# A change to a kernel

A Trainium2 kernel in Tile for eight cores. Each change is traced through the code before it is run; then its result is given, and at the end why.

## The inputs

From the reference program:

~~~python
kernel_name = 'mk_seq_preln_d1_jaxref_r4_b1bb38'
~~~

The reference program's inputs, by name, type and shape, before any split over the cores:

~~~text
L0_attn_q_x: bfloat16 [4, 2048, 256]
L0_attn_ln1_w: bfloat16 [256]
L0_attn_ln1_b: bfloat16 [256]
L0_attn_wq: bfloat16 [256, 256]
L0_attn_bq: bfloat16 [256]
L0_attn_wk: bfloat16 [256, 256]
L0_attn_bk: bfloat16 [256]
L0_attn_wv: bfloat16 [256, 256]
L0_attn_bv: bfloat16 [256]
L0_attn_wo: bfloat16 [256, 256]
L0_attn_bo: bfloat16 [256]
L0_attn_ln2_w: bfloat16 [256]
L0_attn_ln2_b: bfloat16 [256]
L0_attn_fc_w: bfloat16 [256, 1024]
L0_attn_fc_b: bfloat16 [1024]
L0_attn_proj_w: bfloat16 [1024, 256]
L0_attn_proj_b: bfloat16 [256]
L0_ffn_gate_w: bfloat16 [8, 256]
L0_ffn_gate_b: bfloat16 [8]
L0_ffn_expert_w: bfloat16 [8, 256, 256]
L0_ffn_expert_b: bfloat16 [8, 256]
~~~

## The kernel

This version passes the check below.

~~~python
import numpy as np
import concourse.bass as bass
from concourse import mybir
from concourse.libnrt import PhysicalAddress, get_dma_mask_from_physical, logical_to_physical_core_id
BF = mybir.dt.bfloat16
F32 = mybir.dt.float32
U32 = mybir.dt.uint32
ALU = mybir.AluOpType
ACTF = mybir.ActivationFunctionType
AX = mybir.AxisListType
PE = mybir.EngineType.PE
NB = 4
NR = 8
TOK = 256
EPS = 1e-5
BIG = float(2.0 ** 120)
def input_shard_spec():
    return {"L0_attn_q_x": (None, ("core_a", "core_b", "hbm"), None)}
def _pattern():
    pat = np.zeros((128, 2, 8), np.float32)
    for p in range(128):
        b = p % 32 - 16
        if 0 <= b < 8:
            pat[p, 1, b] = 1.0
            pat[p, 0, :] = -BIG
            pat[p, 0, b] = 0.0
    return pat
def kernel(tc, ins, outs):
    nc = tc.nc
    g = {k.replace("L0_", ""): v for k, v in ins.items()}
    x_d = g["attn_q_x"]
    out_d = outs[0]
    V, S, P, T = nc.vector, nc.scalar, nc.gpsimd, nc.tensor
    ident_d = nc.inline_tensor(np.eye(128, dtype=np.float32), name="ident_c")
    pat_d = nc.inline_tensor(_pattern().reshape(128, 16), name="pat_c")
    fT_dram = [nc.dram_tensor(f"fT_s{b}", [4, 128, TOK], BF) for b in range(NB)]
    v_dram = [nc.dram_tensor(f"v_s{b}", [16, 8, 32, 17], BF) for b in range(NB)]
    a_dram = [nc.dram_tensor(f"a_s{b}", [16, 8, 32, 16], BF) for b in range(NB)]
    with (
        tc.sbuf_pool(name="const", bufs=1) as cp,
        tc.sbuf_pool(name="work", bufs=3) as wp,
        tc.sbuf_pool(name="keep", bufs=1) as kp,
        tc.psum_pool(name="ps", bufs=8) as pp,
    ):
        def psum(dt=F32):
            return pp.tile([128, 512 if dt == F32 else 1024], dt, name="ps", tag="ps")
        Y = nc.sync
        xs = [kp.tile([128, 2, 256], BF, name=f"x{b}") for b in range(NB)]
        def load_x(b):
            Y.dma_start(out=xs[b][:], in_=x_d[b, :, :].rearrange("(p t) d -> p t d", t=2))
        identf = cp.tile([128, 128], F32, name="identf")
        pat32 = cp.tile([128, 2, 8], F32, name="pat32")
        wq_s = cp.tile([128, 2, 3, 256], BF, name="wqkv_raw")
        def col(eng, name, k):
            t = cp.tile([128, k], BF, name=name + "_col")
            eng.dma_start(out=t[:], in_=g[name][:].rearrange("(k p) -> p k", p=128))
            return t
        wo = cp.tile([128, 2, 256], BF, name="wo")
        bo = cp.tile([128, 256], BF, name="bo")
        brow = cp.tile([1, 3, 256], BF, name="brow")
        pb_bc = cp.tile([128, 256], BF, name="pb_bc")
        def wload(eng, i, n):
            eng.dma_start(out=wq_s[:, :, i, :], in_=g["attn_" + n][:, :].rearrange("(k p) n -> p k n", p=128))
        load_x(0)
        ln1w = col(Y, "attn_ln1_w", 2)
        S.dma_start(out=identf[:], in_=ident_d[:, :])
        wload(S, 0, "wq")
        load_x(1)
        wload(S, 1, "wk")
        Y.dma_start(out=pat32[:], in_=pat_d[:, :].rearrange("p (a b) -> p a b", a=2))
        ln1b = col(S, "attn_ln1_b", 2)
        load_x(2)
        wload(S, 2, "wv")
        load_x(3)
        for i, n in enumerate(("bq", "bk", "bv")):
            Y.dma_start(out=brow[:, i, :], in_=g["attn_" + n][:].unsqueeze(0))
        fc_raw = cp.tile([128, 2, 1024], BF, name="fc_raw")
        pj = cp.tile([128, 8, 256], BF, name="pj")
        ew = cp.tile([128, 8, 2, 256], BF, name="ew_raw")
        gw = cp.tile([8, 256], BF, name="gw")
        gb = cp.tile([1, 8], BF, name="gb")
        eb = cp.tile([128, 8, 256], BF, name="eb")
        vecs = {}
        def mid_loads():
            Y.dma_start(out=wo[:], in_=g["attn_wo"][:, :].rearrange("(k p) n -> p k n", p=128))
            Y.dma_start(out=bo[0:1, :], in_=g["attn_bo"][:].unsqueeze(0))
            Y.dma_start(out=fc_raw[:], in_=g["attn_fc_w"][:, :].rearrange("(k p) n -> p k n", p=128))
        def late_loads():
            Y.dma_start(out=pj[:], in_=g["attn_proj_w"][:, :].rearrange("(k p) n -> p k n", p=128))
            Y.dma_start(out=ew[:], in_=g["ffn_expert_w"][:, :, :].rearrange("e (k p) d -> p e k d", p=128))
            Y.dma_start(out=pb_bc[:], in_=g["attn_proj_b"][:].partition_broadcast(128))
            vecs["ln2w"] = col(Y, "attn_ln2_w", 2)
            vecs["ln2b"] = col(Y, "attn_ln2_b", 2)
            vecs["fcb"] = col(Y, "attn_fc_b", 8)
            Y.dma_start(out=eb[0:1], in_=g["ffn_expert_b"][:, :].unsqueeze(0))
            Y.dma_start(out=gw[:], in_=g["ffn_gate_w"][:, :])
            Y.dma_start(out=gb[:], in_=g["ffn_gate_b"][:].unsqueeze(0))
        neg1 = cp.tile([128, 1], F32, name="neg1")
        V.memset(neg1[:], -1.0)
        warm = cp.tile([128, 1], F32, name="warm")
        S.activation(out=warm[:], in_=neg1[:], func=ACTF.Exp)
        zero = cp.tile([128, 256], BF, name="zero")
        V.memset(zero[:], 0.0)
        ps = psum()
        for _ in range(26):
            T.matmul(ps[:, 0:256], lhsT=zero[:, 0:128], rhs=zero[:], start=True, stop=True)
        expo = cp.tile([128, 4], F32, name="expo")
        V.memset(expo[:, 0:2], -0.5)
        V.memset(expo[:, 2:4], 0.5)
        ones_row = cp.tile([128, 256], BF, name="ones_row")
        V.memset(ones_row[:], 0.0)
        V.memset(ones_row[0:1, :], 1.0)
        ones32 = cp.tile([1, 128], F32, name="ones32")
        V.memset(ones32[:], 1.0)
        V.memset(bo[:], 0.0)
        brow2 = cp.tile([128, 3, 256], BF, name="brow2")
        V.memset(brow2[:], 0.0)
        pat = cp.tile([128, 2, 8], BF, name="pat")
        ident = cp.tile([128, 128], BF, name="ident")
        ln1w32 = cp.tile([128, 2], F32, name="ln1w32")
        QK = [kp.tile([128, 2, 16, 64], BF, name=f"QK{b}") for b in range(NB)]
        vs = [kp.tile([128, 16, 2, 17], BF, name=f"v{b}") for b in range(NB)]
        def fill_pattern(b, eng):
            for i in range(2):
                eng.tensor_copy(
                    out=QK[b][:, i, :, :].rearrange("p h (n a) -> p h n a", n=8),
                    in_=pat[:, i, :].unsqueeze(1).unsqueeze(3).to_broadcast([128, 16, 8, 8]),
                )
            eng.memset(vs[b][:, :, :, 16:17], 1.0)
        wqkv = cp.tile([128, 2, 3, 256], BF, name="wqkv")
        def scale_w(i):
            for k in range(2):
                if i < 1:
                    V.tensor_scalar(out=wqkv[:, k, i], in0=wq_s[:, k, i], scalar1=ln1w32[:, k : k + 1], scalar2=None, op0=ALU.mult)
                else:
                    S.activation(out=wqkv[:, k, i], in_=wq_s[:, k, i], func=ACTF.Copy, scale=ln1w32[:, k : k + 1])
        def brows():
            for i in range(3):
                ps = psum()
                T.matmul(ps[0:1, 0:256], lhsT=ln1b[:, 0:1], rhs=wq_s[:, 0, i, :], start=True, stop=False)
                T.matmul(ps[0:1, 0:256], lhsT=ln1b[:, 1:2], rhs=wq_s[:, 1, i, :], start=False, stop=True)
                V.scalar_tensor_tensor(
                    out=brow2[0:1, i, :], in0=ps[0:1, 0:256], scalar=1.0 if i < 2 else 0.0, in1=brow[:, i, :],
                    op0=ALU.add, op1=ALU.add)
        fcw = cp.tile([128, 2, 1024], BF, name="fcw")
        fcb2 = cp.tile([128, 8], F32, name="fcb2")
        ewT = cp.tile([128, 2, 8, 256], BF, name="ewT")
        gwT = cp.tile([128, 2, 8], F32, name="gwT")
        gb256 = cp.tile([1, 8], F32, name="gb256")
        ln2w32 = cp.tile([128, 2], F32, name="ln2w32")
        def setup_fc():
            V.tensor_copy(out=ln2w32[:], in_=vecs["ln2w"][:])
            for k in range(2):
                V.tensor_scalar(out=fcw[:, k], in0=fc_raw[:, k], scalar1=ln2w32[:, k : k + 1], scalar2=None, op0=ALU.mult)
            ps = psum()
            for m in range(8):
                for k in range(2):
                    T.matmul(ps[:, m : m + 1], lhsT=fc_raw[:, k, m * 128 : (m + 1) * 128], rhs=vecs["ln2b"][:, k : k + 1],
                             start=(k == 0), stop=(k == 1))
            yield
            V.tensor_tensor(out=fcb2[:], in0=ps[:, 0:8], in1=vecs["fcb"][:], op=ALU.add)
            ps = psum(BF)
            for k in range(2):
                T.transpose(ps[:, k * 8 : (k + 1) * 8], gw[:, k * 128 : (k + 1) * 128], ident[0:8, 0:8])
            yield
            V.tensor_copy(out=gwT[:].rearrange("p k e -> p (k e)"), in_=ps[:, 0:16])
            V.tensor_scalar(out=gb256[:], in0=gb[:], scalar1=float(TOK), scalar2=None, op0=ALU.mult)
        def setup_ew(e2):
            ps = psum(BF)
            pv = ps[:].rearrange("p (e k o) -> p e k o", e=2, k=2)
            for e in range(2):
                for ok in range(2):
                    for dk in range(2):
                        T.transpose(pv[:, e, dk, ok * 128 : (ok + 1) * 128],
                                    ew[:, e2 * 2 + e, ok, dk * 128 : (dk + 1) * 128], ident[:])
                yield
            S.copy(out=ewT[:, :, e2 * 2 : e2 * 2 + 2, :].rearrange("p k e o -> p e k o"), in_=pv)
        def stats(src, tag):
            st = wp.tile([128, 2, 6], F32, name="st", tag=tag + "st")
            mv = wp.tile([128, 2, 2], F32, name="mv", tag=tag + "mv", bufs=4)
            for t in range(2):
                V.bn_stats(out=st[:, t, :], in_=src[:, t, :])
            for t in range(2):
                V.bn_aggr(out=mv[:, t, :], in_=st[:, t, :])
            return mv
        def rstd(mv, tag, two=False):
            n = 2 if two else 1
            u = wp.tile([128, n, 2], F32, name="u", tag=tag + "u")
            r = wp.tile([128, n, 2], F32, name="r", tag=tag, bufs=4)
            if two:
                w = wp.tile([128, 2], F32, name="w", tag=tag + "w")
                V.tensor_scalar(out=u[:, 0, :], in0=mv[:, :, 1], scalar1=1.0 + EPS, scalar2=EPS * EPS, op0=ALU.mult, op1=ALU.add)
                V.tensor_scalar(out=w[:], in0=mv[:, :, 1], scalar1=EPS, scalar2=None, op0=ALU.add)
                V.reciprocal(out=w[:], in_=w[:])
                V.tensor_tensor(out=u[:, 1, :], in0=u[:, 0, :], in1=w[:], op=ALU.mult)
            else:
                V.tensor_scalar(out=u[:, 0, :], in0=mv[:, :, 1], scalar1=EPS, scalar2=None, op0=ALU.add)
            P.tensor_tensor(out=r[:], in0=u[:], in1=expo[:, 0 : 2 * n].rearrange("p (a b) -> p a b", b=2), op=ALU.pow)
            return r
        def apply_ln(src, mv, r, z):
            for t in range(2):
                V.tensor_scalar(out=z[:, t, :], in0=src[:, t, :], scalar1=mv[:, t, 0:1], scalar2=r[:, 0, t : t + 1],
                                op0=ALU.subtract, op1=ALU.mult)
        def transp(zz):
            ps = psum(BF)
            pv = ps[:, 0:512].rearrange("p (k c) -> p k c", k=2)
            for t in range(2):
                for k in range(2):
                    T.transpose(pv[:, k, t * 128 : (t + 1) * 128], zz(t, k), ident[:])
            return pv
        def flat(t):
            return t[:].rearrange("p t n -> p (t n)")
        def batch(b):
            mv, r12 = ln1[b]
            z = wp.tile([128, 2, 256], BF, name="z", tag="z", bufs=4)
            apply_ln(xs[b], mv, r12, z)
            yield
            ps = transp(lambda t, k: z[:, t, k * 128 : (k + 1) * 128])
            yield
            zT = wp.tile([128, 2, 256], BF, name="zT", tag="zT")
            S.copy(out=zT[:], in_=ps)
            yield
            fT = wp.tile([128, 4, 256], BF, name="fT", tag="fT")
            def qk_mm(i):
                ps = psum()
                for m in range(2):
                    o = ps[:, m * 256 : (m + 1) * 256]
                    for k in range(2):
                        T.matmul(o, lhsT=wqkv[:, k, i, m * 128 : (m + 1) * 128],
                                 rhs=zT[:, k, :].rearrange("p (n j g) -> p j n g", n=8, j=4), start=(k == 0), stop=False)
                    T.matmul(o, lhsT=brow2[:, i, m * 128 : (m + 1) * 128], rhs=ones_row[:, 0:256], start=False, stop=True)
                return ps
            def qk_exp(ps):
                e = wp.tile([128, 512], BF, name="e", tag="e")
                S.activation(out=e[:], in_=ps[:], func=ACTF.Exp, bias=neg1[:])
                return e
            def qk_elu(i, e, ps):
                V.scalar_tensor_tensor(out=fT[:, 2 * i : 2 * i + 2, :].rearrange("p m c -> p (m c)"), in0=e[:], scalar=1.0,
                                       in1=ps[:], op0=ALU.min, op1=ALU.max)
            q_ps = qk_mm(0)
            yield
            e0 = qk_exp(q_ps)
            k_ps = qk_mm(1)
            yield
            qk_elu(0, e0, q_ps)
            e1 = qk_exp(k_ps)
            v_ps = psum()
            for t in range(2):
                o = v_ps[:, t * 256 : (t + 1) * 256]
                for k in range(2):
                    T.matmul(o, lhsT=zT[:, k, t * 128 : (t + 1) * 128], rhs=wqkv[:, k, 2, :], start=(k == 0), stop=False)
                T.matmul(o, lhsT=ones_row[:, 0:128], rhs=brow2[:, 2, :], start=False, stop=True)
            yield
            qk_elu(1, e1, k_ps)
            S.copy(out=vs[b][:, :, :, 0:16].rearrange("p h t e -> p t h e"),
                   in_=v_ps[:].rearrange("p (t h e) -> p t h e", t=2, h=16))
            yield
            Y.dma_start(out=fT_dram[b][:, :, :].rearrange("i p c -> p i c"), in_=fT[:])
            Y.dma_start(out=v_dram[b][:].rearrange("h (t n) s e -> (n s) (h t) e", t=2),
                        in_=vs[b][:].rearrange("p h t e -> p (h t) e"))
            for _ in range(DMA_W):
                yield
            for j in range(4):
                Y.dma_start(
                    out=QK[b][32 * j : 32 * j + 16].rearrange("d i h c -> d (i h) c"),
                    in_=fT_dram[b][:, :, j * 64 : (j + 1) * 64].rearrange("i (h d) c -> d (i h) c", d=16))
            Vg = wp.tile([128, 32, 17], BF, name="Vg", tag="Vg")
            Y.dma_start(out=Vg[:], in_=v_dram[b][:].rearrange("h n s e -> (h n) s e"))
            yield
            xr = kp.tile([128, 2, 256], BF, name=f"xr{b}")
            P.tensor_tensor(out=xr[:], in0=xs[b][:], in1=pb_bc[:].unsqueeze(1).to_broadcast([128, 2, 256]), op=ALU.add)
            for _ in range(DMA_W):
                yield
            A = wp.tile([128, 32, 16], BF, name="A", tag="A")
            sps, sms, ops = {}, {}, {}
            def stage1(js, i):
                for j in js:
                    sps[j * 2 + i] = psum()
                for gg in range(4):
                    c0 = i * 4 + gg
                    for j in js:
                        T.matmul(sps[j * 2 + i][:, gg * 128 : (gg + 1) * 128],
                                 lhsT=QK[b][32 * j : 32 * j + 24, 1].rearrange("p h (n a) -> p (h n) a", a=8)[:, :, c0],
                                 rhs=QK[b][32 * j : 32 * j + 24, 0].rearrange("p h (n a) -> p (h n) a", a=8)[:, :, c0], start=True, stop=True,
                                 tile_position=(32 * j, 0))
            def mask(js, i):
                for j in js:
                    u = j * 2 + i
                    sm = sms[u] = wp.tile([128, 512], BF, name="sm", tag="sm", bufs=8)
                    if u in (2, 3, 6):
                        V.tensor_scalar(out=sm[:], in0=sps[u][:], scalar1=0.0, scalar2=None, op0=ALU.max)
                    else:
                        S.activation(out=sm[:], in_=sps[u][:], func=ACTF.Relu)
            def stage2(js, i):
                for j in js:
                    u = j * 2 + i
                    if u // 4 not in ops:
                        ops[u // 4] = psum()
                    for gg in range(4):
                        gi = u * 4 + gg
                        T.matmul(ops[u // 4][:, (gi % 16) * 17 : (gi % 16) * 17 + 17],
                                 lhsT=sms[u][:, gg * 128 : (gg + 1) * 128], rhs=Vg[:, gi, :], start=True, stop=True)
            def norm(hf):
                ov = ops[hf][:, 0 : 16 * 17].rearrange("p (g e) -> p g e", e=17)
                dn = wp.tile([128, 16, 1], F32, name="dn", tag="dn")
                V.tensor_scalar(out=dn[:], in0=ov[:, :, 16:17], scalar1=1e-6, scalar2=None, op0=ALU.add)
                V.reciprocal(out=dn[:], in_=dn[:])
                V.tensor_tensor(out=A[:, hf * 16 : (hf + 1) * 16, :], in0=ov[:, :, 0:16],
                                in1=dn[:].to_broadcast([128, 16, 16]), op=ALU.mult)
            parts = [((0, 1), 0), ((0, 1), 1), ((2, 3), 0), ((2, 3), 1)]
            for i in range(7):
                if i < 4:
                    stage1(*parts[i])
                if 1 <= i < 5:
                    mask(*parts[i - 1])
                if 2 <= i < 6:
                    stage2(*parts[i - 2])
                if i == 4:
                    norm(0)
                if i == 6:
                    norm(1)
                yield
            Y.dma_start(out=a_dram[b][:].rearrange("h n s e -> (h n) s e"), in_=A[:])
            for _ in range(DMA_W):
                yield
            at = wp.tile([128, 2, 256], BF, name="at", tag="at")
            for t in range(2):
                Y.dma_start(out=at[:, t, :].rearrange("p (h e) -> p h e", h=16),
                            in_=a_dram[b][:, 4 * t : 4 * t + 4].rearrange("h n s e -> (n s) h e"))
            for _ in range(DMA_W):
                yield
            ps = transp(lambda t, k: at[:, t, k * 128 : (k + 1) * 128])
            yield
            tT = wp.tile([128, 2, 256], BF, name="tT", tag="tT")
            S.copy(out=tT[:], in_=ps)
            yield
            ps = psum()
            for t in range(2):
                o = ps[:, t * 256 : (t + 1) * 256]
                for k in range(2):
                    T.matmul(o, lhsT=tT[:, k, t * 128 : (t + 1) * 128], rhs=wo[:, k, :], start=(k == 0), stop=False)
                T.matmul(o, lhsT=ones_row[:, 0:128], rhs=bo[:], start=False, stop=True)
            yield
            xp = wp.tile([128, 2, 256], BF, name="xp", tag="xp")
            for t in range(2):
                V.scalar_tensor_tensor(out=xp[:, t, :], in0=z[:, t, :], scalar=r12[:, 1, t : t + 1],
                                       in1=ps[:, t * 256 : (t + 1) * 256], op0=ALU.mult, op1=ALU.add)
            mv = stats(xp, "b")
            r = rstd(mv, "r3")
            xs_ = wp.tile([128, 2, 256], BF, name="xs_", tag="xs_")
            P.tensor_tensor(out=xs_[:], in0=xp[:], in1=xr[:], op=ALU.add)
            yield
            yield
            hz = wp.tile([128, 2, 256], BF, name="hz", tag="hz")
            apply_ln(xp, mv, r, hz)
            yield
            ps = transp(lambda t, k: hz[:, t, k * 128 : (k + 1) * 128])
            yield
            hT = wp.tile([128, 2, 256], BF, name="hT", tag="hT")
            S.copy(out=hT[:], in_=ps)
            yield
            gl = wp.tile([128, 8, 256], BF, name="gl", tag="gl")
            fps = {}
            for m2 in range(5):
                if m2 < 4:
                    ps = fps[m2] = psum()
                    for mm in range(2):
                        m = m2 * 2 + mm
                        for k in range(2):
                            T.matmul(ps[:, mm * 256 : (mm + 1) * 256], lhsT=fcw[:, k, m * 128 : (m + 1) * 128], rhs=hT[:, k, :],
                                     start=(k == 0), stop=(k == 1))
                if m2 >= 1:
                    for mm in range(2):
                        m = m2 * 2 - 2 + mm
                        S.activation(out=gl[:, m, :], in_=fps[m2 - 1][:, mm * 256 : (mm + 1) * 256], func=ACTF.Gelu,
                                     bias=fcb2[:, m : m + 1])
                yield
            ps = psum()
            for t in range(2):
                for m in range(8):
                    T.matmul(ps[:, t * 256 : (t + 1) * 256], lhsT=gl[:, m, t * 128 : (t + 1) * 128], rhs=pj[:, m, :],
                             start=(m == 0), stop=(m == 7))
                yield
            x1 = kp.tile([128, 2, 256], BF, name=f"x1_{b}")
            V.tensor_tensor(out=flat(x1), in0=ps[:], in1=flat(xs_), op=ALU.add)
            mv = stats(x1, "c")
            r = rstd(mv, "r4")
            yield
            yield
            y = wp.tile([128, 2, 256], BF, name="y", tag="y")
            apply_ln(x1, mv, r, y)
            yield
            ps = transp(lambda t, k: y[:, t, k * 128 : (k + 1) * 128])
            yield
            ys = wp.tile([128, 2], F32, name="ys", tag="ys")
            yT = wp.tile([128, 2, 256], BF, name="yT", tag="yT", bufs=4)
            for k in range(2):
                S.activation(out=yT[:, k, :], in_=ps[:, k, :], func=ACTF.Copy, accum_out=ys[:, k : k + 1])
            yield
            ps = psum()
            for k in range(2):
                T.matmul(ps[0:1, 0:8], lhsT=ys[:, k : k + 1], rhs=gwT[:, k, :], start=(k == 0), stop=(k == 1))
            yield
            mine = wp.tile([1, 8], F32, name="mine", tag="mine")
            V.tensor_tensor(out=mine[:], in0=ps[0:1, 0:8], in1=gb256[:], op=ALU.add)
            send_gate(b, mine)
            for _ in range(GATE_W):
                yield
            ps = psum()
            T.matmul(ps[:, 0:64], lhsT=ones32[:], rhs=every[b][:].rearrange("p r e -> p (r e)"), start=True, stop=True)
            yield
            L = wp.tile([128, 8], F32, name="L", tag="L")
            V.tensor_reduce(out=L[:], in_=ps[:, 0:64].rearrange("p (r e) -> p e r", r=8), axis=AX.X, op=ALU.add)
            m8 = wp.tile([128, 8], F32, name="m8", tag="m8")
            V.max(out=m8[:], in_=L[:])
            ix = wp.tile([128, 8], U32, name="ix", tag="ix")
            V.max_index(out=ix[:], in_max=m8[:], in_values=L[:])
            d = wp.tile([128, 1], F32, name="d", tag="d")
            V.tensor_tensor(out=d[:], in0=m8[:, 0:1], in1=m8[:, 1:2], op=ALU.subtract)
            yield
            er = [nc.values_load(ix[0:1, r : r + 1], engines=[PE], min_val=0, max_val=7) for r in range(2)]
            th = wp.tile([128, 1], F32, name="th", tag="th")
            S.activation(out=th[:], in_=d[:], func=ACTF.Tanh, scale=0.5 / 2048.0)
            yield
            gt = wp.tile([128, 2], F32, name="gt", tag="gt")
            V.tensor_scalar(out=gt[:, 0:1], in0=th[:], scalar1=0.5, scalar2=0.5, op0=ALU.mult, op1=ALU.add)
            V.tensor_scalar(out=gt[:, 1:2], in0=th[:], scalar1=-0.5, scalar2=0.5, op0=ALU.mult, op1=ALU.add)
            gps = {}
            acc = x1
            for r in range(3):
                if r < 2:
                    ps = gps[r] = psum()
                    for t in range(2):
                        o = ps[:, t * 256 : (t + 1) * 256]
                        for k in range(2):
                            T.matmul(o, lhsT=yT[:, k, t * 128 : (t + 1) * 128],
                                     rhs=ewT[:, k, bass.ds(er[r], 1), :].rearrange("p e o -> p (e o)"),
                                     start=(k == 0), stop=False)
                        T.matmul(o, lhsT=ones_row[:, 0:128], rhs=eb[:, bass.ds(er[r], 1), :].rearrange("p e o -> p (e o)"),
                                 start=False, stop=True)
                if r >= 1:
                    G = wp.tile([128, 2, 256], BF, name="G", tag="G")
                    S.activation(out=flat(G), in_=gps[r - 1][:], func=ACTF.Gelu)
                    nx = wp.tile([128, 2, 256], BF, name="nx", tag=f"nx{r}")
                    V.scalar_tensor_tensor(out=flat(nx), in0=flat(G), scalar=gt[:, r - 1 : r], in1=flat(acc),
                                           op0=ALU.mult, op1=ALU.add)
                    acc = nx
                yield
            send_out(b, acc)
        def setup():
            yield from setup_fc()
            for e2 in range(4):
                yield from setup_ew(e2)
        DMA_W, GATE_W = 3, 6
        LAG = 7
        ln1 = {}
        def ln1_stats(b):
            mv = stats(xs[b], "a")
            ln1[b] = mv, rstd(mv, "r12", True)
        every = [kp.tile([1, 8, 8], F32, name=f"ev{b}") for b in range(NB)]
        recv = [kp.tile([128, 8, 512], BF, name=f"rc{b}") for b in range(NB)]
        ET = mybir.EngineType
        with (
            tc.collective(replica_groups=[list(range(8))], shared_outs=[e[:] for e in every] + [e[:] for e in recv], sems=8) as cc,
            tc.manual_schedule(engines={ET.PE, ET.Activation, ET.DVE, ET.Pool, ET.SP}),
        ):
            def send_gate(b, mine):
                n = cc.remote_dma_broadcast_einops(every[b][:], mine[:], remote_sem=cc.sems[b], repeat="R p e -> S p R e")
                cc.wait_inc(cc.sems[b], n, acquire=[every[b][:]])
            def phys_of(lg, node):
                return logical_to_physical_core_id(lg, node, trn_type="TRN2")
            def send_out(b, acc):
                cs = cc.sems[4 + b]
                for arm in tc.SwitchCoreId([ET.Pool, ET.SP], n=512):
                    rank = arm.logical % 8
                    phys = [phys_of(arm.logical - rank + r, arm.node_id_4) for r in range(8)]
                    if rank == 0:
                        Y.dma_start(out=out_d[b, 0:TOK, :].rearrange("(p t) d -> p (t d)", p=128), in_=flat(acc))
                        n = sum(bin(get_dma_mask_from_physical(phys[r], phys[0])).count("1") for r in range(1, 8))
                        cc.wait_inc(cs, n, acquire=[recv[b][:]])
                        Y.dma_start(out=out_d[b, TOK:, :].rearrange("(r p t) d -> p r (t d)", r=7, p=128), in_=recv[b][:, 1:8])
                    else:
                        to = PhysicalAddress.from_phys(phys[0])
                        cc.remote_dma(recv[b][:, rank, :], flat(acc), remote_sem=cs, pid=to.pnc, routing_id=to.rid,
                                      dma_engine_mask=get_dma_mask_from_physical(phys[rank], phys[0]))
            V.tensor_copy(out=ident[:], in_=identf[:])
            ln1_stats(0)
            V.tensor_copy(out=ln1w32[:], in_=ln1w[:])
            V.tensor_copy(out=pat[:], in_=pat32[:])
            scale_w(0)
            scale_w(1)
            scale_w(2)
            ln1_stats(1)
            P.memset(eb[:], 0.0)
            mid_loads()
            late_loads()
            fill_pattern(0, P)
            starts = [0, 7, 14, 21]
            work = [(starts[b], batch(b)) for b in range(NB)] + [(22, setup())]
            extra = {0: [brows, lambda: ln1_stats(2)], 2: [lambda: ln1_stats(3), lambda: fill_pattern(1, V)],
                     4: [lambda: fill_pattern(2, P)], 8: [lambda: fill_pattern(3, P)]}
            slot = 0
            while work:
                for start, gen in list(work):
                    if slot >= start and next(gen, 0) == 0:
                        work.remove((start, gen))
                for f in extra.get(slot, ()):
                    f()
                slot += 1
~~~

## The check

Each version is built for the chip and then run in the instruction-level simulator with its race detector on. The run must end, and the outputs must be finite and agree with the reference within bounds. A version can fail by a data race, a semaphore race, a deadlock, NaN or inf, wrong values, a read of memory that it has not written, or a refusal by the build. The simulator fills memory that was never written with NaN and refuses most reads of bytes that still belong to an earlier tile. Tile gives a tile its slot at its first write; tiles of one tag take their slots in the order in which the code first writes them, while other ready work may be reordered; a deadlock over slots is found when the kernel is built. The race detector takes semaphore waits and drains, with what follows from them, as order. Queue order serves between TensorE's matmuls and transposes, except in the row-tile case below; on another engine it does not order a compute instruction's write after an earlier compute instruction's read, whatever the distance. It also counts as data races, when nothing orders them, two engines on one PSUM bank and 32-partition quadrant, reads included; two matmuls from different row tiles of one tiling mode into one bank and quadrant; and two Pool instructions in which different Q7 cores both read or both write the same 16 partitions, the cores being counted from each operand's start partition. A wait on an engine's compute instruction covers its earlier compute instructions. Most reads of SBUF or PSUM bytes last written under another tensor's name are refused, padding included.

## Change 1, to the kernel above

~~~diff
--- before.py
+++ after.py
@@ -148,7 +148,9 @@
         gwT = cp.tile([128, 2, 8], F32, name="gwT")
         gb256 = cp.tile([1, 8], F32, name="gb256")
         ln2w32 = cp.tile([128, 2], F32, name="ln2w32")
+        done = {""}
         def setup_fc():
+            yield dict(DVE=0.85, PE=0.5, ps=2)
             V.tensor_copy(out=ln2w32[:], in_=vecs["ln2w"][:])
             for k in range(2):
                 V.tensor_scalar(out=fcw[:, k], in0=fc_raw[:, k], scalar1=ln2w32[:, k : k + 1], scalar2=None, op0=ALU.mult)
@@ -157,36 +159,79 @@
                 for k in range(2):
                     T.matmul(ps[:, m : m + 1], lhsT=fc_raw[:, k, m * 128 : (m + 1) * 128], rhs=vecs["ln2b"][:, k : k + 1],
                              start=(k == 0), stop=(k == 1))
-            yield
+            yield dict(DVE=0.1, PE=0.1)
             V.tensor_tensor(out=fcb2[:], in0=ps[:, 0:8], in1=vecs["fcb"][:], op=ALU.add)
             ps = psum(BF)
             for k in range(2):
                 T.transpose(ps[:, k * 8 : (k + 1) * 8], gw[:, k * 128 : (k + 1) * 128], ident[0:8, 0:8])
-            yield
+            yield dict(DVE=0.2, free=2)
             V.tensor_copy(out=gwT[:].rearrange("p k e -> p (k e)"), in_=ps[:, 0:16])
             V.tensor_scalar(out=gb256[:], in0=gb[:], scalar1=float(TOK), scalar2=None, op0=ALU.mult)
+            done.add("fc")
         def setup_ew(e2):
+            yield dict(PE=0.25, ps=1)
             ps = psum(BF)
             pv = ps[:].rearrange("p (e k o) -> p e k o", e=2, k=2)
             for e in range(2):
+                if e:
+                    yield dict(PE=0.25)
                 for ok in range(2):
                     for dk in range(2):
                         T.transpose(pv[:, e, dk, ok * 128 : (ok + 1) * 128],
                                     ew[:, e2 * 2 + e, ok, dk * 128 : (dk + 1) * 128], ident[:])
-                yield
+            yield dict(ACT=0.9, free=1)
             S.copy(out=ewT[:, :, e2 * 2 : e2 * 2 + 2, :].rearrange("p k e o -> p e k o"), in_=pv)
-        def stats(src, tag):
+            if e2 == 3:
+                done.add("ew")
+        def interleave(gens):
+            free = dict.fromkeys(("PE", "ACT", "DVE", "POOL", "SP", "DMA"), 0.0)
+            banks = [0.0] * 8
+            jobs = [[t, h, g, next(g), 0] for t, h, g in gens]
+            while jobs:
+                best = None
+                for job in jobs:
+                    ready, h, _, c, _ = job
+                    start = ready
+                    for e in ("PE", "ACT", "DVE", "POOL", "SP"):
+                        if c.get(e, 0):
+                            start = max(start, free[e])
+                    n = c.get("ps", 0)
+                    if n > len(banks) or c.get("need", "") not in done:
+                        continue
+                    if n:
+                        start = max(start, sorted(banks)[n - 1])
+                    if best is None or start + h < best[0] - 1e-9:
+                        best = (start + h, start, job)
+                _, start, job = best
+                ready, h, gen, c, held = job
+                n = c.get("ps", 0)
+                banks.sort()
+                banks[:] = banks[n:]
+                end = start
+                for e in ("PE", "ACT", "DVE", "POOL", "SP"):
+                    if c.get(e, 0):
+                        free[e] = max(free[e], start) + c[e] + 0.03
+                        end = max(end, free[e])
+                    if c.get(e + "a", 0):
+                        free[e] = max(free[e], start) + c[e + "a"]
+                if c.get("dma", 0):
+                    free["DMA"] = max(free["DMA"], start + 1.0) + c["dma"]
+                    end = max(end, free["DMA"] + 1.0)
+                end += c.get("lat", 0.17)
+                banks.extend([end] * c.get("free", 0))
+                job[0] = end
+                job[3] = next(gen, None)
+                if job[3] is None:
+                    jobs.remove(job)
+        def stats(src, tag, _=True, two=False):
+            n = 2 if two else 1
             st = wp.tile([128, 2, 6], F32, name="st", tag=tag + "st")
             mv = wp.tile([128, 2, 2], F32, name="mv", tag=tag + "mv", bufs=4)
+            u = wp.tile([128, n, 2], F32, name="u", tag=tag + "u", bufs=4)
             for t in range(2):
                 V.bn_stats(out=st[:, t, :], in_=src[:, t, :])
             for t in range(2):
                 V.bn_aggr(out=mv[:, t, :], in_=st[:, t, :])
-            return mv
-        def rstd(mv, tag, two=False):
-            n = 2 if two else 1
-            u = wp.tile([128, n, 2], F32, name="u", tag=tag + "u")
-            r = wp.tile([128, n, 2], F32, name="r", tag=tag, bufs=4)
             if two:
                 w = wp.tile([128, 2], F32, name="w", tag=tag + "w")
                 V.tensor_scalar(out=u[:, 0, :], in0=mv[:, :, 1], scalar1=1.0 + EPS, scalar2=EPS * EPS, op0=ALU.mult, op1=ALU.add)
@@ -195,6 +240,10 @@
                 V.tensor_tensor(out=u[:, 1, :], in0=u[:, 0, :], in1=w[:], op=ALU.mult)
             else:
                 V.tensor_scalar(out=u[:, 0, :], in0=mv[:, :, 1], scalar1=EPS, scalar2=None, op0=ALU.add)
+            return mv, u
+        def rpow(u, tag):
+            n = u.shape[1]
+            r = wp.tile([128, n, 2], F32, name="r", tag=tag, bufs=4)
             P.tensor_tensor(out=r[:], in0=u[:], in1=expo[:, 0 : 2 * n].rearrange("p (a b) -> p a b", b=2), op=ALU.pow)
             return r
         def apply_ln(src, mv, r, z):
@@ -212,14 +261,14 @@
             return t[:].rearrange("p t n -> p (t n)")
         def batch(b):
             mv, r12 = ln1[b]
+            yield dict(DVE=0.52)
             z = wp.tile([128, 2, 256], BF, name="z", tag="z", bufs=4)
             apply_ln(xs[b], mv, r12, z)
-            yield
+            yield dict(PE=0.25, ps=1)
             ps = transp(lambda t, k: z[:, t, k * 128 : (k + 1) * 128])
-            yield
+            yield dict(ACT=0.48, free=1)
             zT = wp.tile([128, 2, 256], BF, name="zT", tag="zT")
             S.copy(out=zT[:], in_=ps)
-            yield
             fT = wp.tile([128, 4, 256], BF, name="fT", tag="fT")
             def qk_mm(i):
                 ps = psum()
@@ -237,11 +286,12 @@
             def qk_elu(i, e, ps):
                 V.scalar_tensor_tensor(out=fT[:, 2 * i : 2 * i + 2, :].rearrange("p m c -> p (m c)"), in0=e[:], scalar=1.0,
                                        in1=ps[:], op0=ALU.min, op1=ALU.max)
+            yield dict(PE=0.7, ps=3)
             q_ps = qk_mm(0)
-            yield
+            yield dict(ACT=0.57, PE=0.7)
             e0 = qk_exp(q_ps)
             k_ps = qk_mm(1)
-            yield
+            yield dict(DVE=0.6, ACT=0.57, PE=0.7)
             qk_elu(0, e0, q_ps)
             e1 = qk_exp(k_ps)
             v_ps = psum()
@@ -250,27 +300,23 @@
                 for k in range(2):
                     T.matmul(o, lhsT=zT[:, k, t * 128 : (t + 1) * 128], rhs=wqkv[:, k, 2, :], start=(k == 0), stop=False)
                 T.matmul(o, lhsT=ones_row[:, 0:128], rhs=brow2[:, 2, :], start=False, stop=True)
-            yield
+            yield dict(DVE=0.6, ACT=0.48, free=3)
             qk_elu(1, e1, k_ps)
             S.copy(out=vs[b][:, :, :, 0:16].rearrange("p h t e -> p t h e"),
                    in_=v_ps[:].rearrange("p (t h e) -> p t h e", t=2, h=16))
-            yield
+            yield dict(SP=0.8, dma=2.6)
             Y.dma_start(out=fT_dram[b][:, :, :].rearrange("i p c -> p i c"), in_=fT[:])
             Y.dma_start(out=v_dram[b][:].rearrange("h (t n) s e -> (n s) (h t) e", t=2),
                         in_=vs[b][:].rearrange("p h t e -> p (h t) e"))
-            for _ in range(DMA_W):
-                yield
+            yield dict(SP=1.9, dma=1.9, POOLa=1.1)
             for j in range(4):
                 Y.dma_start(
                     out=QK[b][32 * j : 32 * j + 16].rearrange("d i h c -> d (i h) c"),
                     in_=fT_dram[b][:, :, j * 64 : (j + 1) * 64].rearrange("i (h d) c -> d (i h) c", d=16))
             Vg = wp.tile([128, 32, 17], BF, name="Vg", tag="Vg")
             Y.dma_start(out=Vg[:], in_=v_dram[b][:].rearrange("h n s e -> (h n) s e"))
-            yield
             xr = kp.tile([128, 2, 256], BF, name=f"xr{b}")
             P.tensor_tensor(out=xr[:], in0=xs[b][:], in1=pb_bc[:].unsqueeze(1).to_broadcast([128, 2, 256]), op=ALU.add)
-            for _ in range(DMA_W):
-                yield
             A = wp.tile([128, 32, 16], BF, name="A", tag="A")
             sps, sms, ops = {}, {}, {}
             def stage1(js, i):
@@ -287,7 +333,7 @@
                 for j in js:
                     u = j * 2 + i
                     sm = sms[u] = wp.tile([128, 512], BF, name="sm", tag="sm", bufs=8)
-                    if u in (2, 3, 6):
+                    if j % 2 == 0:
                         V.tensor_scalar(out=sm[:], in0=sps[u][:], scalar1=0.0, scalar2=None, op0=ALU.max)
                     else:
                         S.activation(out=sm[:], in_=sps[u][:], func=ACTF.Relu)
@@ -309,6 +355,17 @@
                                 in1=dn[:].to_broadcast([128, 16, 16]), op=ALU.mult)
             parts = [((0, 1), 0), ((0, 1), 1), ((2, 3), 0), ((2, 3), 1)]
             for i in range(7):
+                c = dict(PE=0.0, ACT=0.0, DVE=0.0, ps=5 * (i == 0), free={4: 3, 6: 2}.get(i, 0))
+                if i < 4:
+                    c["PE"] += 0.35
+                if 1 <= i < 5:
+                    c["ACT"] += 0.48
+                    c["DVE"] += 0.6
+                if 2 <= i < 6:
+                    c["PE"] += 0.5
+                if i in (4, 6):
+                    c["DVE"] += 0.85
+                yield c
                 if i < 4:
                     stage1(*parts[i])
                 if 1 <= i < 5:
@@ -319,49 +376,53 @@
                     norm(0)
                 if i == 6:
                     norm(1)
-                yield
+            yield dict(SP=0.4, dma=0.4)
             Y.dma_start(out=a_dram[b][:].rearrange("h n s e -> (h n) s e"), in_=A[:])
-            for _ in range(DMA_W):
-                yield
+            yield dict(SP=0.8, dma=1.8)
             at = wp.tile([128, 2, 256], BF, name="at", tag="at")
             for t in range(2):
                 Y.dma_start(out=at[:, t, :].rearrange("p (h e) -> p h e", h=16),
                             in_=a_dram[b][:, 4 * t : 4 * t + 4].rearrange("h n s e -> (n s) h e"))
-            for _ in range(DMA_W):
-                yield
+            yield dict(PE=0.25, ps=1)
             ps = transp(lambda t, k: at[:, t, k * 128 : (k + 1) * 128])
-            yield
+            yield dict(ACT=0.48, free=1)
             tT = wp.tile([128, 2, 256], BF, name="tT", tag="tT")
             S.copy(out=tT[:], in_=ps)
-            yield
+            yield dict(PE=0.7, ps=1)
             ps = psum()
             for t in range(2):
                 o = ps[:, t * 256 : (t + 1) * 256]
                 for k in range(2):
                     T.matmul(o, lhsT=tT[:, k, t * 128 : (t + 1) * 128], rhs=wo[:, k, :], start=(k == 0), stop=False)
                 T.matmul(o, lhsT=ones_row[:, 0:128], rhs=bo[:], start=False, stop=True)
-            yield
+            yield dict(DVE=2.0, free=1)
             xp = wp.tile([128, 2, 256], BF, name="xp", tag="xp")
             for t in range(2):
                 V.scalar_tensor_tensor(out=xp[:, t, :], in0=z[:, t, :], scalar=r12[:, 1, t : t + 1],
                                        in1=ps[:, t * 256 : (t + 1) * 256], op0=ALU.mult, op1=ALU.add)
-            mv = stats(xp, "b")
-            r = rstd(mv, "r3")
+            mv, u = stats(xp, "b", True)
+            yield dict(POOL=0.7, POOLa=1.1)
+            r = rpow(u, "r3")
             xs_ = wp.tile([128, 2, 256], BF, name="xs_", tag="xs_")
             P.tensor_tensor(out=xs_[:], in0=xp[:], in1=xr[:], op=ALU.add)
-            yield
-            yield
+            yield dict(DVE=0.52)
             hz = wp.tile([128, 2, 256], BF, name="hz", tag="hz")
             apply_ln(xp, mv, r, hz)
-            yield
+            yield dict(PE=0.25, ps=1)
             ps = transp(lambda t, k: hz[:, t, k * 128 : (k + 1) * 128])
-            yield
+            yield dict(ACT=0.48, free=1)
             hT = wp.tile([128, 2, 256], BF, name="hT", tag="hT")
             S.copy(out=hT[:], in_=ps)
-            yield
-            gl = wp.tile([128, 8, 256], BF, name="gl", tag="gl")
+            gl = wp.tile([128, 8, 256], BF, name="gl", tag="gl", bufs=2)
             fps = {}
             for m2 in range(5):
+                c = dict(PE=0.0, ACT=0.0, ps=0, free=0, need="fc")
+                c["ps"], c["free"] = 2 * (m2 == 0), 2 * (m2 == 4)
+                if m2 < 4:
+                    c["PE"] = 0.45
+                if m2 >= 1:
+                    c["ACT"] = 0.72
+                yield c
                 if m2 < 4:
                     ps = fps[m2] = psum()
                     for mm in range(2):
@@ -374,41 +435,42 @@
                         m = m2 * 2 - 2 + mm
                         S.activation(out=gl[:, m, :], in_=fps[m2 - 1][:, mm * 256 : (mm + 1) * 256], func=ACTF.Gelu,
                                      bias=fcb2[:, m : m + 1])
-                yield
-            ps = psum()
-            for t in range(2):
+            for t in range(2):
+                yield dict(PE=0.9, ps=1 - t)
+                if t == 0:
+                    ps = psum()
                 for m in range(8):
                     T.matmul(ps[:, t * 256 : (t + 1) * 256], lhsT=gl[:, m, t * 128 : (t + 1) * 128], rhs=pj[:, m, :],
                              start=(m == 0), stop=(m == 7))
-                yield
+            yield dict(DVE=1.75, free=1)
             x1 = kp.tile([128, 2, 256], BF, name=f"x1_{b}")
             V.tensor_tensor(out=flat(x1), in0=ps[:], in1=flat(xs_), op=ALU.add)
-            mv = stats(x1, "c")
-            r = rstd(mv, "r4")
-            yield
-            yield
+            mv, u = stats(x1, "c", True)
+            yield dict(POOL=0.7)
+            r = rpow(u, "r4")
+            yield dict(DVE=0.52)
             y = wp.tile([128, 2, 256], BF, name="y", tag="y")
             apply_ln(x1, mv, r, y)
-            yield
+            yield dict(PE=0.25, ps=1)
             ps = transp(lambda t, k: y[:, t, k * 128 : (k + 1) * 128])
-            yield
+            yield dict(ACT=0.72, free=1)
             ys = wp.tile([128, 2], F32, name="ys", tag="ys")
             yT = wp.tile([128, 2, 256], BF, name="yT", tag="yT", bufs=4)
             for k in range(2):
                 S.activation(out=yT[:, k, :], in_=ps[:, k, :], func=ACTF.Copy, accum_out=ys[:, k : k + 1])
-            yield
+            yield dict(PE=0.1, ps=1)
             ps = psum()
             for k in range(2):
                 T.matmul(ps[0:1, 0:8], lhsT=ys[:, k : k + 1], rhs=gwT[:, k, :], start=(k == 0), stop=(k == 1))
-            yield
+            yield dict(DVE=0.08, free=1)
             mine = wp.tile([1, 8], F32, name="mine", tag="mine")
             V.tensor_tensor(out=mine[:], in0=ps[0:1, 0:8], in1=gb256[:], op=ALU.add)
+            yield dict(POOL=0.3, lat=4.2)
             send_gate(b, mine)
-            for _ in range(GATE_W):
-                yield
+            yield dict(PE=0.1, ps=1)
             ps = psum()
             T.matmul(ps[:, 0:64], lhsT=ones32[:], rhs=every[b][:].rearrange("p r e -> p (r e)"), start=True, stop=True)
-            yield
+            yield dict(DVE=0.7, free=1, lat=0.6)
             L = wp.tile([128, 8], F32, name="L", tag="L")
             V.tensor_reduce(out=L[:], in_=ps[:, 0:64].rearrange("p (r e) -> p e r", r=8), axis=AX.X, op=ALU.add)
             m8 = wp.tile([128, 8], F32, name="m8", tag="m8")
@@ -417,17 +479,29 @@
             V.max_index(out=ix[:], in_max=m8[:], in_values=L[:])
             d = wp.tile([128, 1], F32, name="d", tag="d")
             V.tensor_tensor(out=d[:], in0=m8[:, 0:1], in1=m8[:, 1:2], op=ALU.subtract)
-            yield
-            er = [nc.values_load(ix[0:1, r : r + 1], engines=[PE], min_val=0, max_val=7) for r in range(2)]
-            th = wp.tile([128, 1], F32, name="th", tag="th")
-            S.activation(out=th[:], in_=d[:], func=ACTF.Tanh, scale=0.5 / 2048.0)
-            yield
-            gt = wp.tile([128, 2], F32, name="gt", tag="gt")
-            V.tensor_scalar(out=gt[:, 0:1], in0=th[:], scalar1=0.5, scalar2=0.5, op0=ALU.mult, op1=ALU.add)
-            V.tensor_scalar(out=gt[:, 1:2], in0=th[:], scalar1=-0.5, scalar2=0.5, op0=ALU.mult, op1=ALU.add)
             gps = {}
             acc = x1
-            for r in range(3):
+            for r in range(4):
+                c = dict(PE=0.0, ACT=0.0, DVE=0.0, ps=0, free=0, need="ew")
+                if r < 2:
+                    c["PE"] = 0.7 if r else 1.4
+                    c["ps"] = 2 - 2 * r
+                if r == 0:
+                    c["ACT"] = 0.1
+                if 1 <= r < 3:
+                    c["ACT"] = 0.48
+                    c["free"] = 2 * (r == 2)
+                if r >= 2:
+                    c["DVE"] = 0.7
+                yield c
+                if r == 0:
+                    er = [nc.values_load(ix[0:1, i : i + 1], engines=[PE], min_val=0, max_val=7) for i in range(2)]
+                    th = wp.tile([128, 1], F32, name="th", tag="th")
+                    S.activation(out=th[:], in_=d[:], func=ACTF.Tanh, scale=0.5 / 2048.0)
+                if r == 1:
+                    gt = wp.tile([128, 2], F32, name="gt", tag="gt")
+                    V.tensor_scalar(out=gt[:, 0:1], in0=th[:], scalar1=0.5, scalar2=0.5, op0=ALU.mult, op1=ALU.add)
+                    V.tensor_scalar(out=gt[:, 1:2], in0=th[:], scalar1=-0.5, scalar2=0.5, op0=ALU.mult, op1=ALU.add)
                 if r < 2:
                     ps = gps[r] = psum()
                     for t in range(2):
@@ -438,25 +512,23 @@
                                      start=(k == 0), stop=False)
                         T.matmul(o, lhsT=ones_row[:, 0:128], rhs=eb[:, bass.ds(er[r], 1), :].rearrange("p e o -> p (e o)"),
                                  start=False, stop=True)
-                if r >= 1:
+                if r >= 2:
+                    nx = wp.tile([128, 2, 256], BF, name="nx", tag=f"nx{r}")
+                    V.scalar_tensor_tensor(out=flat(nx), in0=flat(G), scalar=gt[:, r - 2 : r - 1], in1=flat(acc),
+                                           op0=ALU.mult, op1=ALU.add)
+                    acc = nx
+                if 1 <= r < 3:
                     G = wp.tile([128, 2, 256], BF, name="G", tag="G")
                     S.activation(out=flat(G), in_=gps[r - 1][:], func=ACTF.Gelu)
-                    nx = wp.tile([128, 2, 256], BF, name="nx", tag=f"nx{r}")
-                    V.scalar_tensor_tensor(out=flat(nx), in0=flat(G), scalar=gt[:, r - 1 : r], in1=flat(acc),
-                                           op0=ALU.mult, op1=ALU.add)
-                    acc = nx
-                yield
+            yield dict(POOL=0.5, SP=1.0, dma=3.0)
             send_out(b, acc)
         def setup():
-            yield from setup_fc()
-            for e2 in range(4):
-                yield from setup_ew(e2)
-        DMA_W, GATE_W = 3, 6
-        LAG = 7
+            for f in [setup_ew(e2) for e2 in range(4)]:
+                yield from f
         ln1 = {}
         def ln1_stats(b):
-            mv = stats(xs[b], "a")
-            ln1[b] = mv, rstd(mv, "r12", True)
+            mv, u = stats(xs[b], "a", True, True)
+            ln1[b] = mv, rpow(u, "r12")
         every = [kp.tile([1, 8, 8], F32, name=f"ev{b}") for b in range(NB)]
         recv = [kp.tile([128, 8, 512], BF, name=f"rc{b}") for b in range(NB)]
         ET = mybir.EngineType
@@ -495,15 +567,10 @@
             mid_loads()
             late_loads()
             fill_pattern(0, P)
-            starts = [0, 7, 14, 21]
-            work = [(starts[b], batch(b)) for b in range(NB)] + [(22, setup())]
-            extra = {0: [brows, lambda: ln1_stats(2)], 2: [lambda: ln1_stats(3), lambda: fill_pattern(1, V)],
-                     4: [lambda: fill_pattern(2, P)], 8: [lambda: fill_pattern(3, P)]}
-            slot = 0
-            while work:
-                for start, gen in list(work):
-                    if slot >= start and next(gen, 0) == 0:
-                        work.remove((start, gen))
-                for f in extra.get(slot, ()):
-                    f()
-                slot += 1
+            brows()
+            ln1_stats(2)
+            fill_pattern(1, V)
+            ln1_stats(3)
+            fill_pattern(2, P)
+            fill_pattern(3, P)
+            interleave([(0.0, 0.0, batch(b)) for b in range(NB)] + [(6.0, 0.4, setup_fc()), (14.0, 0.4, setup())])
~~~

### Trace

1. The hunks, in order.
- `done = {""}` and `yield dict(...)` in `setup_fc` and `setup_ew`: costs, `ps` and `free` counts for PSUM tag `ps`; `done` gains "fc" and "ew".
- New `interleave`: a build-time Python list scheduler with 8 counted banks.
- `stats` now also makes `u` (tags `au`, `bu`, `cu`, 4 bufs); `rpow` does the Pool power.
- `batch`: each bare `yield` becomes a cost dict; waiting yields disappear; `mask` splits by `j % 2`; `gl` gets `bufs=2`; the expert loop has four trips, with `G` consumed one trip later.
- `setup()` no longer includes `setup_fc`; `ln1_stats` is adapted.
- Tail: `brows`, `ln1_stats(2)`, `fill_pattern(1, V)`, `ln1_stats(3)`, `fill_pattern(2, P)` and `(3, P)` all come before `interleave`.

2. Python mechanics of `interleave`. A job is `[t, h, g, next(g), 0]`; the dict in slot 3 describes the code that runs at the following `next(gen, None)`, so costs and code are aligned. `batch(b)` reads `ln1[b]` at its first `next`, and all four `ln1_stats` calls precede it. `vecs` is filled by `late_loads()` earlier. `jobs.remove(job)` finds the list by identity or by distinct generators. No unbound name appears: `er`, `th`, `gt` and `G` are generator locals set on trips 0, 0, 1 and 1.

3. Can every job be skipped, leaving `best` as `None`? A job holding banks never asks for more inside its phase: the attention takes 5 at `i == 0`, q/k/v takes 3, FFN takes 2 at `m2 == 0`, the experts take 2 at `r == 0`. A job blocked by `need="fc"` or `need="ew"` at its phase start holds nothing. The setup jobs carry no `need`. A holder can therefore always continue and free, and `done.add("fc")` runs in the last resume of `setup_fc`. This closes.

4. Do the counts match the live tiles?
- q/k/v: 3 tiles, freed after `qk_elu(1, ...)` and the copy from `v_ps`. Exact.
- Attention trip 0: two `sps`. Trip 1: two more (4), then the mask retires two. Trip 3: old 2, new 2, `ops[0]`: 5. Trip 4: the mask retires the last two, `ops[1]` appears, `norm(0)` retires `ops[0]`; `free` 3 leaves 2 counted against one live. Trip 6 frees 2.
- FFN: `fps[1]` is written while `fps[0]` is live, 2; each later tile follows the Gelu of two earlier.
- Projection: `ps=1 - t`, one. Experts: two, `gps[1]` read on trip 2 where 2 are freed.
- `setup_fc`: 2 taken, at most 1 live in code order, 2 freed. `setup_ew`: 1 and 1.
In code order at most 8 are live, so a tile's predecessor has all its readers earlier in the code. The `brows` tiles and the warm-up tile are finished before `interleave`. PSUM alone cannot make a cycle.

5. SBUF tags are not counted by `interleave`. Does `zT` (3 bufs) get a fourth write too early? By hand: z chunks start at 0, 0.55, 1.10, 1.65; batch 0 q starts at 2.10, batch 1 q at 2.83. Then 2 banks remain, so batch 2 cannot take 3. Ties go to the earlier job, so batch 0 emits `v_ps` at 5.02, before batch 3's transpose (about 6.5). The fourth `zT` write follows the last read of the first. `fT` likewise: batch 0 stores at about 7.2, before batch 3 begins q. `e` has at most one live tile per batch, and at most two batches in the phase.

6. `Vg` has 3 bufs. Batch 0's load is near 12 and its attention near 16; batch 3's load comes out near 20, before batch 0's stage2 trip 5 near 21. So the fourth `Vg` DMA sits on SP until TensorE finishes batch 0's stage2. Does that stage2 need anything behind it on SP? It needs `QK[0]` and `Vg` of batch 0, issued long before; the next SP work is batch 0's `a_dram` store, after `norm(1)`. Two attentions need 10 banks, so batch 1 waits for trip 4 of batch 0, and batch 3's stage1 is far later. That is a delay, not a cycle.

7. `gl` with 2 bufs: could the third batch's Gelu block ACT while an earlier batch still needs ACT? The danger is a batch C trip `m2 == 1` placed between Gelus of batch A. Attention serializes batches by about 5 units (step 6), while `gl` lives about 0.65 to 5.5 units after FFN start. Where two FFNs compete, they alternate on ACT and ties favour the earlier job, so the third is held back. If C enters while A is in projection, all of A's Gelus already precede it on ACT, and the TensorE projection can run and release `gl`. A cycle would then need a bank held by a later ACT reader ahead of A's projection; with an attention holding 5, FFN 2 and projection 1, no third FFN fits. The hand times are approximate, so a small residue stays.

8. Other longer-lived tags: `z`, the stats outputs, `r3`, `r4`, `yT` have 4 bufs for four batches. `sm` has 8, at most 4 live in one attention. `xs_`, `xp`, `Vg` and the gate tiles have 3; a fourth `d` or `ix` write waiting on batch 0's expert trip 0 waits on TensorE and ACT, and `setup_ew`, which that trip needs, uses no VectorE. No cycle.

9. Reads of shared results. FFN trips carry `need="fc"`, so `fcw` and `fcb2` are emitted first; `gwT` and `gb256` also precede. Expert trips carry `need="ew"`, set after the copy for `e2 == 3`. `QK` patterns and the ones column precede the DMA and copy that overwrite around them. `brow2` is filled before every q matmul. Nothing is read unwritten.

10. Values. Trip 2 uses `gt[:, 0:1]` with `G` from trip 1, then creates the next `G`; trip 3 uses `gt[:, 1:2]`. The accumulation is `x1`, then `nx2`, then `nx3`; the same sum. `rpow` takes `n` from `u.shape[1]`: 2 for LN1, giving exponents −0.5 and +0.5; 1 otherwise, −0.5. `mask` moves ReLU between VectorE and ScalarE only; both may read PSUM and write bf16 SBUF, and the Trainium skill's page "PSUM — Partial Sum Buffer" warns of collisions on one bank and quadrant. Each `sps` tile has one reader and its own bank.

11. Row tiles: each `sps` tile is written by one `j` only, and a reused bank has a reader's wait between. Pool operands of the power and adds all start at partition 0 over 128 partitions, so core k stays with its own partitions.

12. Cross-core order: each batch keeps its own `cc.sems[b]` and `cc.sems[4 + b]`, and every core is given the same emission order. Rank 0's wait for `send_out(b)` depends on peers' work placed before the same point, so no cross-core cycle. How `cc.wait_inc` is placed on an engine is not printed; its call and `acquire` are unchanged.

13. Space: `gl` loses one 4 KiB buffer, `u` adds some tens of bytes. No growth to sum.

14. Weighing: the bank accounting, the `need` gates and the arithmetic all hold. The riskiest new access is the third `gl` write with `bufs=2`; the 5-bank attention reservation `ps=5 * (i == 0)` and the earlier-job tie rule keep the batches apart. The forecast is a pass, with a slot deadlock as the main alternative.

Verdict before the run: it passes the check (chance of passing: 80 in 100).

### Result

The version passed the check.

## Why change 1 passed

A near version read memory that it had not written, or went out of bounds:

~~~text
concourse.bass_interp.WorkerFailure: Worker process crashed during simulation: 1 (exit code 1), 2 (exit code 1), 3 (exit code 1), 4 (exit code 1), 5 (exit code 1), 6 (exit code 1), 7 (exit code 1), 8 (exit code 1)
Worker 1 raised RuntimeError: Attempt to read data for sbuf tensor fcw_195 (id: 44) accessed memory that's uninitialized
(The other workers' errors are in this exception's `raised`, and on stderr.)
~~~

From that version to this one (the hunks that bear on the fault; 3 others are left out):

~~~diff
--- before.py
+++ after.py
@@ -149,6 +149,7 @@
         gb256 = cp.tile([1, 8], F32, name="gb256")
         ln2w32 = cp.tile([128, 2], F32, name="ln2w32")
+        done = {""}
         def setup_fc():
-            yield dict(DVE=0.85, PE=0.5, ps=1)
+            yield dict(DVE=0.85, PE=0.5, ps=2)
             V.tensor_copy(out=ln2w32[:], in_=vecs["ln2w"][:])
             for k in range(2):
@@ -159,12 +160,13 @@
                     T.matmul(ps[:, m : m + 1], lhsT=fc_raw[:, k, m * 128 : (m + 1) * 128], rhs=vecs["ln2b"][:, k : k + 1],
                              start=(k == 0), stop=(k == 1))
-            yield dict(DVE=0.1, PE=0.1, ps=1, free=1)
+            yield dict(DVE=0.1, PE=0.1)
             V.tensor_tensor(out=fcb2[:], in0=ps[:, 0:8], in1=vecs["fcb"][:], op=ALU.add)
             ps = psum(BF)
             for k in range(2):
                 T.transpose(ps[:, k * 8 : (k + 1) * 8], gw[:, k * 128 : (k + 1) * 128], ident[0:8, 0:8])
-            yield dict(DVE=0.2, free=1)
+            yield dict(DVE=0.2, free=2)
             V.tensor_copy(out=gwT[:].rearrange("p k e -> p (k e)"), in_=ps[:, 0:16])
             V.tensor_scalar(out=gb256[:], in0=gb[:], scalar1=float(TOK), scalar2=None, op0=ALU.mult)
+            done.add("fc")
         def setup_ew(e2):
             yield dict(PE=0.25, ps=1)
@@ -180,4 +182,6 @@
             yield dict(ACT=0.9, free=1)
             S.copy(out=ewT[:, :, e2 * 2 : e2 * 2 + 2, :].rearrange("p k e o -> p e k o"), in_=pv)
+            if e2 == 3:
+                done.add("ew")
         def interleave(gens):
             free = dict.fromkeys(("PE", "ACT", "DVE", "POOL", "SP", "DMA"), 0.0)
@@ -193,5 +197,5 @@
                             start = max(start, free[e])
                     n = c.get("ps", 0)
-                    if n > len(banks):
+                    if n > len(banks) or c.get("need", "") not in done:
                         continue
                     if n:
@@ -417,11 +417,10 @@
             fps = {}
             for m2 in range(5):
-                c = dict(PE=0.0, ACT=0.0, ps=0, free=0)
+                c = dict(PE=0.0, ACT=0.0, ps=0, free=0, need="fc")
+                c["ps"], c["free"] = 2 * (m2 == 0), 2 * (m2 == 4)
                 if m2 < 4:
                     c["PE"] = 0.45
-                    c["ps"] = 1
                 if m2 >= 1:
                     c["ACT"] = 0.72
-                    c["free"] = 1
                 yield c
                 if m2 < 4:
@@ -484,13 +483,13 @@
             acc = x1
             for r in range(4):
-                c = dict(PE=0.0, ACT=0.0, DVE=0.0, ps=0, free=0)
+                c = dict(PE=0.0, ACT=0.0, DVE=0.0, ps=0, free=0, need="ew")
                 if r < 2:
                     c["PE"] = 0.7 if r else 1.4
-                    c["ps"] = 1
+                    c["ps"] = 2 - 2 * r
                 if r == 0:
                     c["ACT"] = 0.1
                 if 1 <= r < 3:
                     c["ACT"] = 0.48
-                    c["free"] = 1
+                    c["free"] = 2 * (r == 2)
                 if r >= 2:
                     c["DVE"] = 0.7
@@ -525,5 +524,5 @@
             send_out(b, acc)
         def setup():
-            for f in (setup_fc(), *(setup_ew(e2) for e2 in range(4))):
+            for f in [setup_ew(e2) for e2 in range(4)]:
                 yield from f
         ln1 = {}
@@ -575,3 +574,3 @@
             fill_pattern(2, P)
             fill_pattern(3, P)
-            interleave([(0.0, 0.0, batch(b)) for b in range(NB)] + [(20.0, 0.6, setup())])
+            interleave([(0.0, 0.0, batch(b)) for b in range(NB)] + [(6.0, 0.4, setup_fc()), (14.0, 0.4, setup())])
~~~

The place most easily broken is the emission order that `interleave` chooses. It is ordinary Python that decides which generator's instructions are written first, and Tile derives dependences from that order. A read of `fcw`, `fcb2`, `ewT` or `gwT` written before the setup code has no producer.

The test `c.get("need", "") not in done` keeps it right. FFN trips carry `need="fc"`, and `done.add("fc")` runs only after `setup_fc` has emitted its last write. Expert trips carry `need="ew"`, added after the copy for `e2 == 3`.

The near version had neither the gate nor the early start: `setup_fc` was chained first inside `setup()`, entered at `(20.0, 0.6, setup())`. Its message, "sbuf tensor fcw_195 ... accessed memory that's uninitialized", fits an FFN matmul with `lhsT=fcw[...]` emitted before the `tensor_scalar` that fills `fcw`. The message names the tensor, and in the printed code only the FFN matmuls read `fcw`, so one of them is the reader.

The bank lines differ too. In the printed hunks the near version took banks one at a time across `setup_fc`, the FFN and the expert trips; the passing one reserves 2 at the start of each, as it reserves 3 for q/k/v and 5 for attention, so a job holding banks always can finish and `best` is found. No run printed here shows that part failing.

On a chip. No chip run of this version is shown, and a pass in the simulator leaves that open.

The trace in hindsight. The forecast was right. Step 9 decided it: the `need` gates put every setup write before its reader; step 3 shows that the gates leave the scheduler something to pick.

Step 4 is false in calling the q/k/v count "Exact": `qk_elu(0, e0, q_ps)` is the last reader of `q_ps` and comes before the first write of `v_ps`, so at most two are live in code order and the reserved 3 is one more than needed, which is harmless.

Step 5's times hold: the k chunks of batches 0 and 1 start at 3.56 and 4.29, so TensorE is next free at 4.29 + 0.73 = 5.02, where batch 0 wins the tie with batch 3's transpose and emits `v_ps`.

Step 6 is false in "its attention near 16": batch 2's store, at 11.67, is counted on `DMA` before batch 0's load at 12.50, so that load ends at 19.05; batch 3's load, at 21.65, still comes before batch 0's trip 5, so the order step 6 argues from stands. Steps 6 and 7 rested on estimated times; the build's success settles their slot doubts. Step 12 left `cc.wait_inc` open; by default it executes nothing.

To carry over. When a build-time scheduler reorders the emission of Tile code, check that each consumer of a shared setup tile is gated on the emission of its last write, and that any job holding banks can always proceed to free them.
